# A change to a kernel

A Trainium2 kernel in raw Bass for eight cores. Each change is traced through the code before it is run; then its result is given, and at the end why.

## The inputs

The reference program's inputs, by name, type and shape, before any split over the cores:

~~~text
L0_attn_x: float32 [8, 2048, 1024]
L0_attn_Wq: float32 [1024, 1024]
L0_attn_Wk: float32 [1024, 1024]
L0_attn_Wv: float32 [1024, 1024]
L0_attn_Wo: float32 [1024, 1024]
L0_ffn_ln_gamma: float32 [1024]
L0_ffn_ln_beta: float32 [1024]
L0_ffn_fc1_q: int32 [1024, 4096]
L0_ffn_fc1_scales: float32 [8, 4096]
L0_ffn_fc1_bias: float32 [4096]
L0_ffn_fc2_q: int32 [4096, 1024]
L0_ffn_fc2_scales: float32 [32, 1024]
L0_ffn_fc2_bias: float32 [1024]
~~~

## The kernel

This version passes the check below. Parts that the changes do not touch are left out, as marked.

~~~python
import numpy as np
from contextlib import ExitStack
import concourse.bass as bass
import concourse.mybir as mybir
from concourse.bass_utils import run_bass_kernel_spmd
F32 = mybir.dt.float32
BF16 = mybir.dt.bfloat16
I32 = mybir.dt.int32
AF = mybir.ActivationFunctionType
ALU = mybir.AluOpType
P = 128
T = 2048
D = 1024
FF = 4096
TB = 512
NTB = 4
NP = 8
NU = 32
NSUB = 16
EPS_LN = 1e-5
EPS_PHI = 1e-6
EPS_DEN = 1e-6
CLIP = 32.0
V_O = 0
QB_O = 4160
KB_O = 5184
AM_O = 6208
KN_O = 7232
ST_O = 7744
TQ_O = 8264
TK_O = 8776
OS_O = 9288
PO_O = [10312, 12104]
PD_O = [13896, 16384]
WQ_O = 0
WK_O = 2048
WV_O = 4096
SG_O = 6144
WO_O = 8192
NM_O = 18432
RT_O = [8192, 12288]
PO2_O = [8192, 9984]
PD2_O = [12288, 14336]
RW_N = 19456
XD_O = [0, 4096]
XR_O = 16384
SE_O = 14336
W1_O = [0, 3584]
YO_O = [7168, 9216]
YT_O = 11264
U1_O = 13312
W2_O = [8192, 10240]
ZA_O = 12288
ZB_O = 15360
FX_O = 14336
XB_O = 15872
PR = [(0, 0), (1, 1), (4, 4), (3, 3), (5, 5), (6, 2), (2, 6)]
YQ = [(0, 0), (1, 1), (0, 1), (1, 0)]
PLAST = [None, 0, 1, 4, 3, 5, 6]
CHUNKS = [("q", 0, 0), ("k", 0, 0), ("v", 0, 0), ("v", 0, 1)]
# ... lines 61 to 65 left out
CI = {c: i for i, c in enumerate(CHUNKS)}
NCH = len(CHUNKS)
def cast_slots():
    out = {u: [] for u in range(NU)}
    for p in range(1, NP):
        s = 4 * (p - 1) + (1 if p == 1 else 0)
        out[s] += [CI["q", p, 0], CI["k", p, 0]]
        if p % 2 == 0:
            out[s + 1] += [CI["v", p // 2, 0], CI["v", p // 2, 1]]
    for j in range(8):
        out[26 + j // 2].append(CI["o", j, 0])
    return out
SPLIT = cast_slots()
NPAIR = 2 * NSUB
def prep_at(k):
    if k % 2 == 0 or k == 1:
        return 0
    return 1 if k < 28 else 2
def po_at(k):
    return 1 if k % 2 == 1 and 3 <= k < 26 else 0
def same_place(at, k):
    return max([j for j in range(k) if at(j) == at(k)], default=None)
NST = 2 * NSUB
def fin_step(g):
    return [2 * (g - 18), 2 * (g - 18) + 1] if 18 <= g < 26 else []
def z_tile(k):
    return k % 8, 1 - k // 8
def z_after(r):
    n = [0, 1, 1, 1, 2, 1, 1, 1, 2, 1, 1, 1, 2, 1]
    return range(sum(n[:r]), sum(n[:r + 1]))
def build_nc():
    nc = bass.Bass("TRN2", target_bir_lowering=False)
    def dram(nm, shape, dt=F32, kind="ExternalInput"):
        return nc.dram_tensor(nm, shape, dt, kind=kind).ap()
# ... lines 100 to 115 left out
    o_sc = dram("o_sc", [NP, NTB, P, 1024], BF16, kind="Internal")
    w1_sc = dram("w1_sc", [2 * NSUB, P, 3584], BF16, kind="Internal")
    w2_sc = dram("w2_sc", [2 * NSUB, P, 2048], BF16, kind="Internal")
    s_sc = dram("s_sc", [8, NTB, P, TB], kind="Internal")
    r_sc = dram("r_sc", [2, 4, P, 2048], kind="Internal")
    h_sc = dram("h_sc", [4, P, 7168], BF16, kind="Internal")
    es = ExitStack()
    sbuf = lambda nm, shape, dt=F32: es.enter_context(nc.sbuf_tensor(nm, shape, dt))
    sem = lambda nm: es.enter_context(nc.semaphore(nm))
    with es:
        RX = sbuf("RX", [P, 16384])
        RH = sbuf("RH", [P, 16384])
        RW = sbuf("RW", [P, RW_N])
# ... lines 129 to 134 left out
        BN = sbuf("BN", [P, 12])
        MV = sbuf("MV", [P, 32])
        AV = sbuf("AV", [P, 32])
        NW = sbuf("NW", [P, 32])
        SR = sbuf("SR", [P, 48])
        LT = sbuf("LT", [P, 32])
        DN = sbuf("DN", [P, 16])
        PS = es.enter_context(nc.psum_tensor("PS", [P, 4096], F32))
        XB = RX[:].bitcast(BF16)
        HB = RH[:].bitcast(BF16)
        WB = RW[:].bitcast(BF16)
        HI = RH[:].bitcast(I32)
        WI = RW[:].bitcast(I32)
        def rh(o, n):
            return RH[:, o:o + n]
        def rw(o, n):
            return RW[:, o:o + n]
        def rx(o, n):
            return RX[:, o:o + n]
        def bank(b, o=0, n=512):
            return PS[:, 512 * b + o:512 * b + o + n]
        def hi_t(R, tb, kt, o=0, n=512):
            a = tb * 8192 + kt * 1024 + o
            return R[:, a:a + n]
        def lo_t(R, tb, kt, o=0, n=512):
            a = tb * 8192 + kt * 1024 + 512 + o
            return R[:, a:a + n]
        def split_at(ci):
            kind, i, c = CHUNKS[ci]
            if kind == "q":
                h = 2 * (WQ_O + 1024 * (i % 2))
            elif kind == "k":
                h = 2 * (WK_O + 1024 * (i % 2))
            elif kind == "o":
                h = 2 * (WO_O + 1024 * i)
            else:
                h = 2 * WV_O + 1024 * c
                return h, h + 2048
            return h, h + 1024
        def pd(k, kind, o, n):
            at = prep_at(k)
            if at == 2:
                if kind == 0:
                    return rw(WV_O + o, n)
                return rw(WQ_O + o, n) if o < 1024 else rw(WK_O + o - 1024, n)
            if at == 1:
                return rw(PD2_O[kind] + o, n)
            return rw(PD_O[1] + o, n) if kind else rh(PD_O[0] + o, n)
        def pint(k, kind):
            at = prep_at(k)
            if at == 0 and kind == 0:
                return HI[:, PD_O[0]:PD_O[0] + 1024]
            o = [PD_O, PD2_O, [WV_O, WQ_O]][at][kind]
            return WI[:, o:o + 1024]
        def po(k, kind, o, n):
            if po_at(k):
                a = 2 * PO2_O[kind] + o
                return WB[:, a:a + n]
            a = 2 * PO_O[kind] + o
            return HB[:, a:a + n]
        def rt(b, tt):
            return rw(RT_O[b % 2] + 1024 * tt, 1024)
        def zt(H, nt, blk):
            t = 8 * (1 - blk) + nt
            if H == 0:
                return rx(512 * t, 512)
            return rx(ZA_O + 512 * t, 512) if t < 8 else rw(ZB_O + 512 * (t - 8), 512)
        def fx(e, o):
            if e < 8:
                return rx(1024 * e + o, 512)
            if e < 11:
                return rw(W1_O[0] + 1024 * (e - 8) + o, 512)
            return rh(1024 * (e - 11) + o, 512)
        def ybank(g, m):
            return (7 * g + m) % 3
        def st(j):
            return ST_O + 65 * (j % 8)
        def v_at(b, tt):
            return V_O + (4 * b + tt) * 260
# ... lines 214 to 227 left out
        pdq = [sem("pdq%d" % i) for i in range(2)]
        psm = sem("psm")
        phi = [sem("phi%d" % i) for i in range(2)]
        plo = [sem("plo%d" % i) for i in range(2)]
        pst = [[sem("pst%d%d" % (i, j)) for j in range(2)] for i in range(2)]
        qd = sem("qd")
        kd = sem("kd")
        vd = sem("vd")
        ad = sem("ad")
        ktd = sem("ktd")
        bd = sem("bd")
        cd = sem("cd")
        dd = sem("dd")
        qmn = sem("qmn")
        qln = sem("qln")
        qev = sem("qev")
        kmn = sem("kmn")
        kln = sem("kln")
        kev = sem("kev")
        vev = sem("vev")
        kne = sem("kne")
        aev = sem("aev")
        sev = sem("sev")
        nev = sem("nev")
        ohi = sem("ohi")
        olo = sem("olo")
        ost = [sem("ost%d" % i) for i in range(2)]
        orl = [sem("orl%d" % i) for i in range(NTB)]
        wod = sem("wod")
        wev = sem("wev")
        sst = [sem("sst%d" % i) for i in range(2)]
        hrl = sem("hrl")
        hxl = [sem("hxl%d" % i) for i in range(2)]
        hsb = sem("hsb")
        hxr = sem("hxr")
        hxh = sem("hxh")
        h2x = sem("h2x")
        h2s = sem("h2s")
        hmu = sem("hmu")
        htm = sem("htm")
        hhi = sem("hhi")
        hlo = sem("hlo")
        hos = sem("hos")
        hrd = [sem("hrd%d" % i) for i in range(7)]
        w1l = [sem("w1l%d" % i) for i in range(2)]
        w2l = [sem("w2l%d" % i) for i in range(2)]
        ypd = sem("ypd")
        ycp = sem("ycp")
        yad = sem("yad")
        ysl = sem("ysl")
        yhi = sem("yhi")
        yop = sem("yop")
        zd = sem("zd")
        zev = sem("zev")
        zxl = sem("zxl")
        zxa = sem("zxa")
        fpl = sem("fpl")
        fpg = sem("fpg")
        fpo = sem("fpo")
        fps = sem("fps")
        fxl = [sem("fxl%d" % i) for i in range(16)]
# ... lines 289 to 293 left out
        LDC = 16 * 6
        block = es.enter_context(nc.Block())
        @block.sync
        def _(sync):
            def load_x_rows(b):
                for tt in range(4):
                    if b >= 2:
                        sync.wait_ge(thd, 8 * (b - 1))
                    r = 4 * b + tt
                    sync.dma_start(out=rt(b, tt), in_=x_in[r * P:(r + 1) * P, :]
                                   ).then_inc(xnl[r], 16)
            def load_chunk(ci):
                kind, i, c = CHUNKS[ci]
                if ci >= 2:
                    sync.wait_ge(wlo, ci - 1)
                src = {"q": wq, "k": wk, "v": wv, "o": wo}[kind]
                sync.dma_start(out=rw(SG_O + 1024 * (ci % 2), 1024),
                               in_=src[i][:, 1024 * c:1024 * c + 1024]
                               ).then_inc(wsl[ci % 2], 16)
# ... lines 313 to 328 left out
            def keep_prep(k):
                for kind in range(2):
                    sync.wait_ge(plo[kind], k + 1)
                    dst, n = [(w1_sc, 3584), (w2_sc, 2048)][kind]
                    sync.dma_start(out=dst[k], in_=po(k, kind, 0, n)
                                   ).then_inc(pst[kind][k % 2], 16)
# ... lines 335 to 349 left out
            for u in range(NU):
# ... lines 351 to 361 left out
                if u < 28:
                    sync.wait_ge(olo, u + 1)
                    sync.dma_start(out=o_sc[p, b],
                                   in_=HB[:, 2 * OS_O + 1024 * (u % 2):
                                          2 * OS_O + 1024 * (u % 2) + 1024]
                                   ).then_inc(ost[u % 2], 16)
                if p == 7:
                    sync.wait_ge(kd, 28 + b + 1)
                    sync.wait_ge(ost[b % 2], 16 * ((24 + b) // 2 + 1))
                    sync.dma_start(
                        out=XB[:, b * 8192:b * 8192 + 7 * 1024]
                        .rearrange("r (p w) -> r p w", p=7),
                        in_=o_sc[0:7, b].rearrange("p r w -> r p w")
                    ).then_inc(orl[b], 16)
            keep_prep(NPAIR - 1)
            def load_h(n):
                H, k = divmod(n, 4)
                if k == 0:
                    if H == 0:
                        for kind in range(2):
                            sync.wait_ge(plo[kind], NPAIR)
                        sync.wait_ge(dd, NU)
                        sync.wait_ge(st2, 48)
                    else:
                        sync.wait_ge(hmu, 4)
                    for j in range(3):
                        sync.dma_start(
                            out=rw(XR_O + 1024 * j, 1024),
                            in_=st_sc[j:j + 1, 1024 * H:1024 * H + 1024]
                            .partition_broadcast(P)).then_inc(hrl, 16)
                if n == 0:
                    sync.wait_ge(kd, NU)
                elif n == 1:
                    sync.wait_ge(vd, 64)
                    sync.wait_ge(wlo, NCH)
                else:
                    sync.wait_ge(hlo, n - 1)
                d = XD_O[n % 2]
                src = xt.rearrange("(j k r) t -> k r j t", j=2, k=4)[k]
                t = 1024 * H
                sync.dma_start(out=rw(d + 512, 1024).rearrange("r (j t) -> r j t", j=2),
                               in_=src[:, :, t:t + 512]).then_inc(hxl[n % 2], 16)
                sync.dma_start(out=rw(d, 3072).rearrange("r (j w) -> r j w", j=2)[:, :, 0:512],
                               in_=src[:, :, t + 512:t + 1024]).then_inc(hxl[n % 2], 16)
            def keep_2x(n):
                H, k = divmod(n, 4)
                sync.wait_ge(h2x, n + 1)
                sync.dma_start(out=r_sc[H, k], in_=rw(XD_O[n % 2] + 2048, 2048)
                               ).then_inc(h2s, 16)
            def load_w1(g):
                o = 2 * W1_O[g % 2]
                i = 2 * (g % NSUB)
                sync.dma_start(out=WB[:, o:o + 7168].rearrange("r (c w) -> r c w", c=2),
                               in_=w1_sc[i:i + 2].rearrange("c r w -> r c w")
                               ).then_inc(w1l[g % 2], 16)
            load_h(0)
            load_h(1)
            keep_2x(0)
            for n in range(8):
                if n + 1 < 8:
                    keep_2x(n + 1)
                if n >= 4:
                    sync.wait_ge(hlo, n + 1)
                    sync.dma_start(out=h_sc[n - 4], in_=XB[:, 0:7168]).then_inc(hos, 16)
                if n + 2 < 8:
                    load_h(n + 2)
                if n >= 6:
                    for j in range(2):
                        sync.wait_ge(pst[0][j], 16 * (NPAIR // 2))
                    load_w1(n - 6)
            def load_w2(g):
                o = 2 * W2_O[g % 2]
                i = 2 * (g % NSUB)
                sync.dma_start(out=XB[:, o:o + 4096].rearrange("r (c w) -> r c w", c=2),
                               in_=w2_sc[i:i + 2].rearrange("c r w -> r c w")
                               ).then_inc(w2l[g % 2], 16)
            def load_2x(H, k):
                nt, blk = z_tile(k)
                if 16 * H + k >= 1:
                    sync.wait_ge(zxa, 16 * H + k)
                o = 512 * (2 * blk + nt // 4)
                sync.dma_start(out=rh(XB_O, 512), in_=r_sc[H, nt % 4][:, o:o + 512]
                               ).then_inc(zxl, 16)
            def load_fp(f):
                nt, blk = z_tile(f)
                if f >= 1:
                    sync.wait_ge(fps, 16 * f)
                sync.dma_start(out=rh(FX_O, 512), in_=xt[nt * P:nt * P + P, TB * blk:TB * blk + TB]
                               ).then_inc(fpl, 16)
                sync.dma_start(out=rh(FX_O + 512, 512), in_=s_sc[nt, blk]).then_inc(fpl, 16)
            def keep_fp(f):
                nt, blk = z_tile(f)
                sync.wait_ge(fpo, f + 1)
                sync.dma_start(out=outt[nt * P:nt * P + P, TB * blk:TB * blk + TB],
                               in_=rh(FX_O, 512)).then_inc(fps, 16)
            def load_last(e):
                nt, blk = z_tile(e)
                sync.dma_start(out=fx(e, 0),
                               in_=xt[nt * P:nt * P + P, 1024 + TB * blk:1024 + TB * blk + TB]
                               ).then_inc(fxl[e], 16)
                sync.dma_start(out=fx(e, 512), in_=s_sc[nt, 2 + blk]).then_inc(fxl[e], 16)
            for j in range(2):
                sync.wait_ge(pst[1][j], 16 * (NPAIR // 2))
            sync.wait_ge(h2s, 16 * 8)
            sync.wait_ge(wod, 32)
            load_w2(0)
            load_w2(1)
            for g in range(NST):
                H, i = divmod(g, NSUB)
                if 4 <= i < 12:
                    load_2x(H, 2 * (i - 4))
                    load_2x(H, 2 * (i - 4) + 1)
                if g == NSUB:
                    for j in range(2):
                        sync.wait_ge(sst[j], 16 * 16)
                for f in fin_step(g):
                    load_fp(f)
                    keep_fp(f)
                if g == NSUB - 1:
                    sync.wait_ge(hos, 16 * 4)
                    for m in range(7):
                        sync.wait_ge(ypd, 7 * g + m + 1)
                        o = 512 * PR[m][1]
                        for lo in range(2):
                            sync.dma_start(
                                out=HB[:, 0:4 * 7168].rearrange("r (k w) -> r k w", k=4)[
                                    :, :, o + 3584 * lo:o + 3584 * lo + 512],
                                in_=h_sc[:, :, o + 3584 * lo:o + 3584 * lo + 512]
                                .rearrange("k r w -> r k w")).then_inc(hrd[m], 16)
                if 1 <= g < NST - 1:
                    sync.wait_ge(zd, 16 * g)
                    load_w2(g + 1)
                if g + 2 < NST:
                    sync.wait_ge(ypd, 7 * (g + 1))
                    load_w1(g + 2)
                if g == NST - 3:
                    sync.wait_ge(fps, 16 * 16)
                    for e in range(8):
                        load_last(e)
                if g == NST - 2:
                    sync.wait_ge(ypd, 7 * (g + 1))
                    for e in range(8, 11):
                        load_last(e)
            sync.wait_ge(ypd, 7 * NST)
            for e in range(11, 16):
                load_last(e)
            for e in range(16):
                nt, blk = z_tile(e)
                if e in (13, 15):
                    sync.wait_ge(oed, e // 2 - 5)
                else:
                    sync.wait_ge(oev, 14 if e == 14 else e + 1)
                sync.dma_start(out=outt[nt * P:nt * P + P, 1024 + TB * blk:1024 + TB * blk + TB],
                               in_=zt(1, nt, blk)).then_inc(fst, 16)
# ... lines 516 to 518 left out
        def _(gpsimd):
            def split_lo(ci):
                h, l = split_at(ci)
                gpsimd.wait_ge(whi, ci + 1)
                gpsimd.tensor_tensor(WB[:, l:l + 1024], rw(SG_O + 1024 * (ci % 2), 1024),
                                     WB[:, h:h + 1024], ALU.subtract).then_inc(wlo, 1)
            def p_sums(k):
                a = lambda o: pd(k, 0, o, 256)
                gpsimd.wait_ge(pdq[0], k + 1)
                gpsimd.tensor_tensor(a(1024), a(0), a(768), ALU.add)
                gpsimd.tensor_tensor(a(1536), a(256), a(0), ALU.subtract)
                gpsimd.drain()
                gpsimd.tensor_tensor(a(1280), a(1024), a(256), ALU.subtract)
                gpsimd.drain()
                gpsimd.tensor_tensor(a(1792), a(512), a(1280), ALU.subtract).then_inc(psm, 1)
            def p_lo(k):
                for kind in range(2):
                    gpsimd.wait_ge(phi[kind], k + 1)
                    o, n = [(256, 1792), (0, 1024)][kind]
                    gpsimd.tensor_tensor(po(k, kind, n, n), pd(k, kind, o, n), po(k, kind, 0, n),
                                         ALU.subtract).then_inc(plo[kind], 1)
            def h_sub(n):
                d = XD_O[n % 2]
                gpsimd.wait_ge(hxl[n % 2], 32 * (n // 2 + 1))
                gpsimd.wait_ge(hrl, 48 * (n // 4 + 1))
                a = rw(d + 512, 1024).rearrange("r (j t) -> r j t", j=2)
                b = rw(d, 3072).rearrange("r (j w) -> r j w", j=2)[:, :, 0:512]
                for j, t in ((0, a), (1, b)):
                    m = rw(XR_O + 512 * j, 512).unsqueeze(1).broadcast_to([P, 2, TB])
                    gpsimd.tensor_tensor(t, t, m, ALU.subtract).then_inc(hsb, 1)
            def h_op(n, lo):
                R, o = (HB, 7168 * n) if n < 4 else (XB, 0)
                return R[:, o + 3584 * lo:o + 3584 * lo + 3584]
            def h_lo(n):
                gpsimd.wait_ge(hhi, n + 1)
                gpsimd.tensor_tensor(h_op(n, 1)[:, 1536:3584], rw(XD_O[n % 2] + 2048, 2048),
                                     h_op(n, 0)[:, 1536:3584], ALU.subtract).then_inc(hlo, 1)
            for ci in range(4):
                split_lo(ci)
            for u in range(NU):
                if u >= 1:
                    p_lo(u - 1)
                for ci in SPLIT[u]:
                    split_lo(ci)
                p_sums(u)
                if u == 3:
                    gpsimd.wait_ge(rst, 4)
                    with nc.allow_non_contiguous_dma(reason="token statistics to rows"):
                        for k in range(3):
                            gpsimd.dma_start(
                                out=st_sc[k].rearrange("(i r) -> r i", r=P),
                                in_=SR[:, 16 * k:16 * k + 16]).then_inc(st2, 16)
            p_lo(NU - 1)
            h_sub(0)
            h_sub(1)
            for n in range(8):
                h_lo(n)
                if n + 2 < 8:
                    h_sub(n + 2)
            def y_lo(g, q):
                i, blk = YQ[q]
                y = 2 * YO_O[g % 2] + 1024 * (2 * i + blk)
                gpsimd.wait_ge(yhi, 4 * g + q + 1)
                gpsimd.tensor_tensor(WB[:, y + 512:y + 1024], rw(YT_O + 512 * q, 512),
                                     WB[:, y:y + 512], ALU.subtract).then_inc(yop, 1)
            for g in range(NST):
                y_lo(g, 0)
                for f in fin_step(g):
# ... lines 587 to 589 left out
                    gpsimd.wait_ge(fpl, 32 * (f + 1))
                    gpsimd.tensor_tensor(z, z, rh(FX_O + 512, 512), ALU.mult)
                    gpsimd.drain()
                    gpsimd.tensor_tensor(rh(FX_O, 512), rh(FX_O, 512), z, ALU.add
                                         ).then_inc(fpo, 1)
                for q in range(1, 4):
# ... lines 596 to 602 left out
        def _(vector):
            def newton(y, a, t, out):
                vector.tensor_tensor(t, y, y, ALU.mult)
                vector.drain()
                vector.tensor_tensor(t, t, a, ALU.mult)
                vector.drain()
                vector.tensor_scalar(t, t, -0.5, 1.5, ALU.mult, ALU.add)
                vector.drain()
                vector.tensor_tensor(out, t, y, ALU.mult)
                vector.drain()
            def row_sums(b, tt):
                i = 4 * b + tt
                vector.wait_ge(xnl[i], 16)
                xn = rt(b, tt)
                vector.bn_stats(BN[:, 0:6], xn[:, 0:512])
                vector.bn_stats(BN[:, 6:12], xn[:, 512:1024])
                vector.drain()
                vector.bn_aggr(MV[:, 2 * i:2 * i + 2], BN[:])
                vector.drain()
            def row_vars(b):
                mv = MV[:, 8 * b:8 * b + 8].rearrange("r (i k) -> r i k", k=2)
                a = AV[:, 8 * b:8 * b + 8]
                vector.tensor_scalar_add(a[:, 0:4].unsqueeze(2), mv[:, :, 1:2], EPS_LN)
                vector.drain()
                vector.scalar_tensor_tensor(a[:, 4:8].unsqueeze(2), a[:, 0:4].unsqueeze(2),
                                            EPS_LN, mv[:, :, 1:2], ALU.mult, ALU.add)
                vector.tensor_copy(SR[:, 4 * b:4 * b + 4].unsqueeze(2), mv[:, :, 0:1])
                vector.drain()
                vector.engine_nop().then_inc(lst, 1)
# ... lines 632 to 645 left out
            def row_stats(b):
                for tt in range(4):
                    row_sums(b, tt)
                row_vars(b)
                row_norm(b)
            def x_lo(b):
                for kt in range(8):
                    vector.wait_ge(xhi, 8 * b + kt + 1)
                    vector.tensor_tensor(lo_t(XB, b, kt), bank(6 + kt % 2), hi_t(XB, b, kt),
                                         ALU.subtract).then_inc(xlo, 1)
            def p_dequant(k, kind):
                vector.wait_ge(pql[kind][k % 2], 32 * (k // 2 + 1))
                vector.scalar_tensor_tensor(pd(k, kind, 0, 1024), pint(k, kind), -128.0,
                                            pd(k, kind, 1024, 1024), ALU.add, ALU.mult
                                            ).then_inc(pdq[kind], 1)
            def min_q(u):
                vector.wait_ge(qd, u + 1)
                vector.tensor_scalar_min(rh(TQ_O, 512), bank(0), CLIP).then_inc(qmn, 1)
            def max_q(u):
                vector.wait_ge(qln, u + 1)
                if u >= 2:
                    vector.wait_ge(cd, 2 * (u - 2) + 2)
                vector.scalar_tensor_tensor(
                    rh(QB_O + 512 * (u % 2), 512), rh(TQ_O, 512), EPS_PHI, bank(0),
                    ALU.add, ALU.max).then_inc(qev, 1)
            def min_k(u):
                vector.wait_ge(kd, u + 1)
                vector.tensor_scalar_min(rh(TK_O, 512), bank(1), CLIP).then_inc(kmn, 1)
            def max_k(u):
                vector.wait_ge(kln, u + 1)
                if u >= 2:
                    vector.wait_ge(ktd, u - 1)
                vector.scalar_tensor_tensor(
                    rh(KB_O + 512 * (u % 2), 512), rh(TK_O, 512), EPS_PHI, bank(1),
                    ALU.add, ALU.max).then_inc(kev, 1)
            def masks(u):
                if u >= 1:
                    vector.wait_ge(cd, 2 * u)
                for i in range(2):
                    vector.wait_ge(ad, 2 * u + i + 1)
                    vector.tensor_tensor(rh(AM_O + 512 * i, 512), bank(3 + i), mask[:],
                                         ALU.mult).then_inc(aev, 1)
            def states(u):
                b = u % 4
                for c in range(4):
# ... lines 691 to 696 left out
                    for h in range(2):
# ... lines 698 to 700 left out
                        if j == 1:
                            vector.tensor_copy(new, src)
                        else:
                            vector.tensor_tensor(new, RH[r0:r1, st(j - 1):st(j - 1) + 65],
                                                 src, ALU.add)
# ... lines 706 to 728 left out
            def o_parts(u):
                p, b = divmod(u, 4)
                if p == 7:
                    return hi_t(XB, b, 7), lo_t(XB, b, 7)
                o = 2 * OS_O + 1024 * (u % 2)
                return HB[:, o:o + 512], HB[:, o + 512:o + 1024]
            def o_lo(u):
                h, l = o_parts(u)
                vector.wait_ge(ohi, u + 1)
                vector.tensor_tensor(l, bank(5), h, ALU.subtract).then_inc(olo, 1)
            def h_unit(n):
                k = n % 4
                d = XD_O[n % 2]
                a = rw(d + 512, 1024).rearrange("r (j t) -> r j t", j=2)
                b = rw(d, 3072).rearrange("r (j w) -> r j w", j=2)[:, :, 0:512]
                for j, t in ((0, a), (1, b)):
                    vector.wait_ge(hsb, 2 * n + j + 1)
                    m = rw(XR_O + 1024 + 512 * j, 512).unsqueeze(1).broadcast_to([P, 2, TB])
                    inst = vector.scalar_tensor_tensor(
                        rw(d + 2048 + 1024 * j, 1024).rearrange("r (j t) -> r j t", j=2),
                        t, 2.0, m, ALU.mult, ALU.mult)
                    if j == 1:
                        inst.then_inc(h2x, 1)
                vector.drain()
                for j, t in ((0, a), (1, b)):
                    m = rw(XR_O + 2048 + 512 * j, 512).unsqueeze(1).broadcast_to([P, 2, TB])
                    inst = vector.tensor_tensor(t, t, m, ALU.mult)
                    if j == 1:
                        inst.then_inc(hmu, 1)
                vector.drain()
                for j in range(2):
                    kt = k + 4 * j
                    h = rw(d + 1024 * j, 1024)
                    inst = vector.tensor_scalar(h, h, gs[:, kt:kt + 1], bs[:, kt:kt + 1],
                                                ALU.mult, ALU.add)
                inst.then_inc(hxr, 1)
                R, o = (HB, 7168 * n) if n < 4 else (XB, 0)
                vector.wait_ge(hxh, n + 1)
                vector.tensor_tensor(R[:, o + 3584:o + 5120], rw(d + 512, 1536), R[:, o:o + 1536],
                                     ALU.subtract)
                vector.wait_ge(h2s, 16 * (n + 1))
                vector.tensor_tensor(rw(d + 2048, 512), rw(d, 512), rw(d + 512, 512),
                                     ALU.subtract)
                vector.tensor_tensor(rw(d + 3072, 512), rw(d + 1536, 512), rw(d, 512),
                                     ALU.subtract)
                vector.drain()
                vector.tensor_tensor(rw(d + 2560, 512), rw(d + 1536, 512), rw(d + 2048, 512),
                                     ALU.subtract)
                vector.drain()
                vector.tensor_tensor(rw(d + 3584, 512), rw(d + 1024, 512), rw(d + 2560, 512),
                                     ALU.subtract).then_inc(htm, 1)
            vector.memset(rh(V_O, 4160).rearrange("r (g e) -> r g e", e=65)[:, :, 64:65], 1.0)
            row_stats(0)
            x_lo(0)
            row_stats(1)
            vector.wait_ge(ldc, LDC)
            min_q(0)
            max_q(0)
            min_k(0)
            max_k(0)
            x_lo(1)
            row_stats(2)
            for u in range(NU):
                nu = u + 1
                masks(u)
                if nu < NU:
                    min_q(nu)
# ... lines 796 to 818 left out
            def z_add(s, k):
                H = s // NSUB
# ... lines 821 to 824 left out
                vector.wait_ge(zd, zi + 1)
                if s % NSUB == 0:
                    if zi == 0:
                        vector.wait_ge(hos, 16 * 4)
                    vector.tensor_scalar(z, src, 1.0, b2s[:, nt:nt + 1], ALU.mult, ALU.add
                                         ).then_inc(zev, 1)
                else:
                    vector.wait_ge(zev, zi - 15)
                    vector.tensor_tensor(z, src, z, ALU.add).then_inc(zev, 1)
            def y_sum(g, a):
                m = [1, 2, 3, 4, 3, 5, 6][a]
                q = {0: 0, 4: 1, 5: 2, 6: 3}
                with_ = [0, 0, 1, 1, 2, 3, 2][a]
                to = rw(YT_O + 512 * q[a], 512) if a in q else rw(
                    U1_O + 512 * {1: 1, 2: 3, 3: 2}[a], 512)
                vector.wait_ge(ypd, 7 * g + m + 1)
                if with_ == 0:
                    vector.wait_ge(ycp, g + 1)
                else:
                    vector.wait_ge(yad, 7 * g + [None, 2, 4, 3][with_])
                if g >= 1:
                    if a in q:
                        vector.wait_ge(yop, 4 * g - 4 + q[a] + 1)
                    else:
                        vector.wait_ge(yad, 7 * g)
                vector.tensor_tensor(to, bank(ybank(g, m)), rw(U1_O + 512 * with_, 512), ALU.add
                                     ).then_inc(yad, 1)
            def add_2x(H, k):
                nt, blk = z_tile(k)
                vector.wait_ge(zxl, 16 * (16 * H + k + 1))
                vector.drain()
                vector.tensor_tensor(zt(H, nt, blk), zt(H, nt, blk), rh(XB_O, 512), ALU.add
                                     ).then_inc(zxa, 1)
                vector.drain()
            def g_mul(e):
                nt, blk = z_tile(e)
                z = zt(1, nt, blk)
                vector.wait_ge(gsi, e + 1)
                vector.wait_ge(fxl[e], 32)
                vector.tensor_tensor(z, z, fx(e, 512), ALU.mult).then_inc(gmu, 1)
                if e in (13, 15):
                    vector.wait_ge(gmu, e + 1)
                    vector.tensor_tensor(z, z, fx(e, 0), ALU.add).then_inc(oed, 1)
            for g in range(NST):
                for r in range(14):
# ... lines 870 to 872 left out
                    if g >= 1:
                        for k in z_after(r):
                            z_add(g - 1, k)
                    if 4 <= g % NSUB < 12 and r in (5, 11):
                        add_2x(g // NSUB, 2 * (g % NSUB - 4) + r // 6)
            for k in range(16):
                z_add(NST - 1, k)
# ... lines 880 to 884 left out
        def _(scalar):
            def split_hi(ci):
# ... lines 887 to 900 left out
                scalar.wait_ge(wsl[ci % 2], 16 * (ci // 2 + 1))
                scalar.copy(WB[:, h:h + 1024], rw(SG_O + 1024 * (ci % 2), 1024)
                            ).then_inc(whi, 1)
            def root(b):
                scalar.wait_ge(lst, b + 1)
                scalar.activation(LT[:, 8:16], AV[:, 8 * b:8 * b + 8], AF.Ln)
                scalar.drain()
                scalar.activation(LT[:, 0:8], LT[:, 8:16], AF.Exp, scale=-0.5
                                  ).then_inc(lse, 1)
            def x_hi(b):
                for kt in range(8):
                    scalar.wait_ge(thd, 8 * b + kt + 1)
                    scalar.copy(hi_t(XB, b, kt), bank(6 + kt % 2)).then_inc(xhi, 1)
            def p_hi(k):
                j = same_place(po_at, k)
                for kind in range(2):
                    if kind == 0:
                        scalar.wait_ge(psm, k + 1)
                    else:
                        scalar.wait_ge(pdq[1], k + 1)
                    if j is not None:
# ... lines 922 to 924 left out
                    o, n = [(256, 1792), (0, 1024)][kind]
                    scalar.copy(po(k, kind, 0, n), pd(k, kind, o, n)).then_inc(phi[kind], 1)
            def soft(done, tmp, at, u, landed):
                scalar.wait_ge(done, u + 1)
                scalar.activation(rh(at, 512), rh(at, 512), AF.Exp)
                scalar.drain()
                scalar.activation(rh(at, 512), rh(at, 512), AF.Ln, bias=1.0
                                  ).then_inc(landed, 1)
            def v_out(v, tt):
                g, b = divmod(v, 4)
                scalar.wait_ge(vd, 4 * v + tt + 1)
                if g >= 1:
                    scalar.wait_ge(cd, 2 * (8 * (g - 1) + 4 + b + 1))
                scalar.copy(rh(v_at(b, tt), 260).rearrange("r (h e) -> r h e", e=65)[:, :, 0:64],
                            bank(2, 0, 256).rearrange("r (h e) -> r h e", e=64)
                            ).then_inc(vev, 1)
            def k_rows(u):
                scalar.wait_ge(ktd, u + 1)
                if u >= 1:
                    scalar.wait_ge(bd, 2 * u)
                scalar.copy(rh(KN_O, 512), bank(5)).then_inc(kne, 1)
            def o_hi(u):
                p, b = divmod(u, 4)
                scalar.wait_ge(dd, u + 1)
                if p == 7:
                    h = hi_t(XB, b, 7)
                else:
                    if u >= 2:
                        scalar.wait_ge(ost[u % 2], 16 * (u // 2))
                    o = 2 * OS_O + 1024 * (u % 2)
                    h = HB[:, o:o + 512]
                scalar.copy(h, bank(5)).then_inc(ohi, 1)
            def wo_out(i):
                scalar.wait_ge(wod, i + 1)
                if i < 2:
                    scalar.wait_ge(plo[0], NPAIR - 1)
                else:
                    scalar.wait_ge(sst[i % 2], 16 * (i // 2))
                scalar.copy(rh(SE_O + 512 * (i % 2), 512), bank(i % 4)).then_inc(wev, 1)
            def s_keep(i):
                tb, jt = divmod(i, 8)
                scalar.wait_ge(wev, i + 1)
                scalar.dma_start(out=s_sc[jt, tb], in_=rh(SE_O + 512 * (i % 2), 512)
                                 ).then_inc(sst[i % 2], 16)
            def h_x(n):
                scalar.wait_ge(hxr, n + 1)
                if n == 0:
                    scalar.wait_ge(cd, 2 * NU)
                    scalar.wait_ge(sev, NU)
                    scalar.wait_ge(qev, NU)
                    scalar.wait_ge(kev, NU)
                    scalar.wait_ge(nev, NU)
                    for j in range(2):
                        scalar.wait_ge(ost[j], 16 * 14)
                        for kind in range(2):
                            scalar.wait_ge(pst[kind][j], 16 * (NPAIR // 2))
                if n == 4:
                    scalar.wait_ge(wod, 8)
                if n >= 5:
                    scalar.wait_ge(hos, 16 * (n - 4))
                R, o = (HB, 7168 * n) if n < 4 else (XB, 0)
                scalar.copy(R[:, o:o + 1536], rw(XD_O[n % 2] + 512, 1536)).then_inc(hxh, 1)
            def h_t(n):
                R, o = (HB, 7168 * n) if n < 4 else (XB, 0)
                scalar.wait_ge(htm, n + 1)
                scalar.copy(R[:, o + 1536:o + 3584], rw(XD_O[n % 2] + 2048, 2048)).then_inc(hhi, 1)
            root(0)
            split_hi(0)
            split_hi(1)
            x_hi(0)
            root(1)
            split_hi(2)
            split_hi(3)
            soft(qmn, 0, TQ_O, 0, qln)
            soft(kmn, 0, TK_O, 0, kln)
            x_hi(1)
            for tt in range(4):
                v_out(0, tt)
                if tt == 1:
                    root(2)
            for u in range(NU):
                nu = u + 1
                nv = nu < NU and (nu // 4) % 2 == 0
                v = 4 * (nu // 8) + nu % 4
                if nv:
                    v_out(v, 0)
                k_rows(u)
                if nv:
                    v_out(v, 1)
                if nu < NU:
                    soft(qmn, 0, TQ_O, nu, qln)
                if nv:
                    v_out(v, 2)
                for ci in SPLIT[u]:
# ... lines 1019 to 1039 left out
            def copy_p(g):
                scalar.wait_ge(ypd, 7 * g + 1)
                if g >= 1:
                    scalar.wait_ge(yad, 7 * (g - 1) + 2)
                scalar.copy(rw(U1_O, 512), bank(ybank(g, 0))).then_inc(ycp, 1)
            def y_silu(g, q):
                i, blk = YQ[q]
                t = rw(YT_O + 512 * q, 512)
                f = 2 * (g % NSUB) + i
                y = 2 * YO_O[g % 2] + 1024 * (2 * i + blk)
                scalar.wait_ge(yad, 7 * g + [1, 5, 6, 7][q])
# ... lines 1051 to 1054 left out
                if g == 0 and q == 0:
                    scalar.wait_ge(hlo, 8)
                scalar.copy(WB[:, y:y + 512], t).then_inc(yhi, 1)
            for g in range(NST):
                copy_p(g)
                y_silu(g, 0)
                for f in fin_step(g):
                    nt, blk = z_tile(f)
                    z = zt(0, nt, blk)
                    scalar.wait_ge(zxa, 16)
                    scalar.wait_ge(zev, 16 * NSUB)
                    scalar.activation(z, z, AF.Silu, scale=0.5).then_inc(fpg, 1)
                for q in range(1, 4):
# ... lines 1068 to 1076 left out
        def _(tensor):
            def mm3(out, lh, ll, rh_, rl, start, stop):
                tensor.matmul(out, lh, rh_, start=start, stop=False)
                tensor.matmul(out, lh, rl, start=False, stop=False)
                return tensor.matmul(out, ll, rh_, start=False, stop=stop)
            def proj_q(u, half):
# ... lines 1083 to 1089 left out
                for kt in range(4 * half, 4 * half + 4):
                    inst = mm3(bank(0), WB[:, w + 128 * kt:w + 128 * kt + 128],
                               WB[:, w + 1024 + 128 * kt:w + 1024 + 128 * kt + 128],
                               hi_t(XB, b, kt), lo_t(XB, b, kt),
                               start=(kt == 0), stop=(kt == 7))
                if half == 1:
                    inst.then_inc(qd, 1)
            def proj_k(u, half):
# ... lines 1098 to 1104 left out
                for kt in range(4 * half, 4 * half + 4):
                    inst = mm3(bank(1), WB[:, w + 128 * kt:w + 128 * kt + 128],
                               WB[:, w + 1024 + 128 * kt:w + 1024 + 128 * kt + 128],
                               hi_t(XB, b, kt), lo_t(XB, b, kt),
                               start=(kt == 0), stop=(kt == 7))
                if half == 1:
                    inst.then_inc(kd, 1)
            def proj_v(v, tt):
# ... lines 1113 to 1118 left out
                for kt in range(8):
                    inst = mm3(bank(2, 0, 256), hi_t(XB, b, kt, 128 * tt, 128),
                               lo_t(XB, b, kt, 128 * tt, 128),
                               WB[:, w + 256 * kt:w + 256 * kt + 256],
                               WB[:, w + 2048 + 256 * kt:w + 2048 + 256 * kt + 256],
                               start=(kt == 0), stop=(kt == 7))
                inst.then_inc(vd, 1)
            def scores(u):
# ... lines 1127 to 1142 left out
                for c in range(4):
                    inst = tensor.transpose(bank(5, 128 * c, 128), rh(k + 128 * c, 128), ident[:])
                inst.then_inc(ktd, 1)
            def state_steps(u):
# ... lines 1147 to 1152 left out
                for c in range(4):
                    if not (b == 3 and c == 3):
                        inst = tensor.matmul(
                            bank(6 + c // 2, 130 * (c % 2), 130), rh(KN_O + 128 * c, 128),
                            rh(v_at(b, c) + 130 * (p % 2), 130), start=True, stop=True)
                    if c % 2 == 1:
                        inst.then_inc(bd, 1)
                    if b == 3 and c == 2:
                        pass
            def outputs(u):
# ... lines 1163 to 1166 left out
                for c in range(4):
                    first = b == 0 and c == 0
                    for h in range(2):
                        inst = tensor.matmul(
                            bank(6 + h, 65 * c, 65), rh(AM_O + 512 * h + 128 * c, 128),
                            rh(v_at(b, c) + 130 * (p % 2) + 65 * h, 65),
                            start=True, stop=first)
                    for h in range(2):
# ... lines 1175 to 1183 left out
            def turn(u):
                tensor.wait_ge(nev, u + 1)
                for c in range(4):
                    inst = tensor.transpose(bank(5, 128 * c, 128), rw(NM_O + 128 * c, 128),
                                            ident[:])
                inst.then_inc(dd, 1)
            def wo_mm(i, half):
                tb, jt = divmod(i, 8)
                if half == 0:
                    tensor.wait_ge(wlo, CI["o", jt, 0] + 1)
                    tensor.wait_ge(orl[tb], 16)
                    tensor.wait_ge(olo, 28 + tb + 1)
                    if i == 0:
                        tensor.wait_ge(qev, NU)
# ... lines 1198 to 1201 left out
                    elif i == 3:
                        tensor.wait_ge(aev, 2 * NU)
                    else:
                        tensor.wait_ge(wev, i - 3)
                w = 2 * (WO_O + 1024 * jt)
                for kt in range(4 * half, 4 * half + 4):
                    inst = mm3(bank(i % 4), WB[:, w + 128 * kt:w + 128 * kt + 128],
                               WB[:, w + 1024 + 128 * kt:w + 1024 + 128 * kt + 128],
                               hi_t(XB, tb, kt), lo_t(XB, tb, kt),
                               start=(kt == 0), stop=(kt == 7))
                if half == 1:
                    inst.then_inc(wod, 1)
            def turn_x(b):
                tensor.wait_ge(hrw, 4 * b + 4)
                for kt in range(8):
                    if 8 * b + kt >= 2:
                        tensor.wait_ge(xlo, 8 * b + kt - 1)
                    for tt in range(4):
                        inst = tensor.transpose(
                            bank(6 + kt % 2, 128 * tt, 128),
                            rt(b, tt)[:, 128 * kt:128 * kt + 128], ident[:])
                    inst.then_inc(thd, 1)
# ... lines 1224 to 1232 left out
            for u in range(NU):
# ... lines 1234 to 1236 left out
                if nu < NU:
                    proj_q(nu, 0)
                else:
                    wo_mm(0, 0)
                if nv:
# ... lines 1242 to 1245 left out
                if nu < NU:
                    proj_q(nu, 1)
                else:
                    wo_mm(0, 1)
                state_steps(u)
                if nu < NU:
                    proj_k(nu, 0)
                else:
                    wo_mm(1, 0)
                if nv:
# ... lines 1256 to 1259 left out
                if nu < NU:
                    proj_k(nu, 1)
                else:
                    wo_mm(1, 1)
                turn(u)
# ... lines 1265 to 1269 left out
            def y_half(g, r):
# ... lines 1271 to 1274 left out
                if r % 2 == 0:
                    h, n = divmod(7 * g + m - 3, 7)
                    if h < 0:
                        if m == 0:
                            tensor.wait_ge(wev, 32)
                    elif n == 0:
                        tensor.wait_ge(ycp, h + 1)
                    else:
                        tensor.wait_ge(yad, 7 * h + PLAST[n] + 1)
                    if g == NSUB:
                        tensor.wait_ge(hrd[m], 32)
                w = 2 * W1_O[g % 2]
                for k in range(2 * (r % 2), 2 * (r % 2) + 2):
# ... lines 1288 to 1291 left out
                    inst = mm3(bank(ybank(g, m)), WB[:, a:a + 128],
                               WB[:, a + 1792:a + 1792 + 128],
                               HB[:, x:x + 512], HB[:, x + 3584:x + 3584 + 512],
                               start=(k == 0), stop=(k == 3))
                if r % 2 == 1:
                    inst.then_inc(ypd, 1)
            def z_mm(s, k):
# ... lines 1299 to 1307 left out
                for i in range(2):
                    a = 2 * W2_O[s % 2] + 2048 * i + 128 * nt
                    y = 2 * YO_O[s % 2] + 1024 * (2 * i + blk)
                    inst = mm3(bank(3 + zi % 5), XB[:, a:a + 128], XB[:, a + 1024:a + 1024 + 128],
                               WB[:, y:y + 512], WB[:, y + 512:y + 1024],
                               start=(i == 0), stop=(i == 1))
# ... lines 1314 to 1323 left out
def _maskw():
    import ml_dtypes
    tril = (np.arange(P)[:, None] <= np.arange(P)[None, :])
    return np.concatenate([tril] * 4, axis=1).astype(ml_dtypes.bfloat16)
_BUILT = {}
_QUAD = ((1, 0), (0, 0), (0, 1), (1, 1))
def _w1_parts(a, rows):
    a = a.reshape(2, 2, 2, rows, NSUB, 2, P)
    a = np.stack([a[j, :, :, :, :, i] for i, j in _QUAD])
    return a.transpose(4, 1, 3, 0, 2, 5).reshape(NSUB, 2, rows, 1024)
def _prep(w1, w2, rows):
    return np.ascontiguousarray(np.stack([w1.reshape(NPAIR, rows, 1024),
                                          w2.reshape(NPAIR, rows, 1024)]))
# ... lines 1337 to 1342 left out
    def by_rows(w, n):
        w = f32(w).reshape(D // n, n, 8, P)
        return np.ascontiguousarray(w.transpose(0, 3, 2, 1).reshape(D // n, P, 8 * n))
# ... lines 1346 to 1366 left out
~~~

## The check

Each version is built for the chip and then run in the instruction-level simulator with its race detector on. The run must end, and the outputs must be finite and agree with the reference within bounds. A version can fail by a data race, a semaphore race, a deadlock, NaN or inf, wrong values, a read of memory that it has not written, or a refusal by the build. The simulator fills memory that was never written with NaN and refuses most reads of bytes that still belong to an earlier tile.

## Change 1, to the kernel above

~~~diff
--- before.py
+++ after.py
@@ -255,7 +255,7 @@
         orl = [sem("orl%d" % i) for i in range(NTB)]
         wod = sem("wod")
         wev = sem("wev")
-        sst = [sem("sst%d" % i) for i in range(2)]
+        sst = [sem("sst%d" % i) for i in range(4)]
         hrl = sem("hrl")
         hxl = [sem("hxl%d" % i) for i in range(2)]
         hsb = sem("hsb")
@@ -422,7 +422,8 @@
                     keep_2x(n + 1)
                 if n >= 4:
                     sync.wait_ge(hlo, n + 1)
-                    sync.dma_start(out=h_sc[n - 4], in_=XB[:, 0:7168]).then_inc(hos, 16)
+                    sync.dma_start(out=h_sc[n - 4], in_=XB[:, 7168 * (n % 2):7168 * (n % 2) + 7168]
+                                   ).then_inc(hos, 16)
                 if n + 2 < 8:
                     load_h(n + 2)
                 if n >= 6:
@@ -468,12 +469,12 @@
             load_w2(1)
             for g in range(NST):
                 H, i = divmod(g, NSUB)
+                if g == 4:
+                    for j in range(4):
+                        sync.wait_ge(sst[j], 16 * 8)
                 if 4 <= i < 12:
                     load_2x(H, 2 * (i - 4))
                     load_2x(H, 2 * (i - 4) + 1)
-                if g == NSUB:
-                    for j in range(2):
-                        sync.wait_ge(sst[j], 16 * 16)
                 for f in fin_step(g):
                     load_fp(f)
                     keep_fp(f)
@@ -547,7 +548,7 @@
                     m = rw(XR_O + 512 * j, 512).unsqueeze(1).broadcast_to([P, 2, TB])
                     gpsimd.tensor_tensor(t, t, m, ALU.subtract).then_inc(hsb, 1)
             def h_op(n, lo):
-                R, o = (HB, 7168 * n) if n < 4 else (XB, 0)
+                R, o = (HB, 7168 * n) if n < 4 else (XB, 7168 * (n % 2))
                 return R[:, o + 3584 * lo:o + 3584 * lo + 3584]
             def h_lo(n):
                 gpsimd.wait_ge(hhi, n + 1)
@@ -762,7 +763,7 @@
                     inst = vector.tensor_scalar(h, h, gs[:, kt:kt + 1], bs[:, kt:kt + 1],
                                                 ALU.mult, ALU.add)
                 inst.then_inc(hxr, 1)
-                R, o = (HB, 7168 * n) if n < 4 else (XB, 0)
+                R, o = (HB, 7168 * n) if n < 4 else (XB, 7168 * (n % 2))
                 vector.wait_ge(hxh, n + 1)
                 vector.tensor_tensor(R[:, o + 3584:o + 5120], rw(d + 512, 1536), R[:, o:o + 1536],
                                      ALU.subtract)
@@ -956,16 +957,16 @@
                 scalar.copy(h, bank(5)).then_inc(ohi, 1)
             def wo_out(i):
                 scalar.wait_ge(wod, i + 1)
-                if i < 2:
+                if i < 4:
                     scalar.wait_ge(plo[0], NPAIR - 1)
                 else:
-                    scalar.wait_ge(sst[i % 2], 16 * (i // 2))
-                scalar.copy(rh(SE_O + 512 * (i % 2), 512), bank(i % 4)).then_inc(wev, 1)
+                    scalar.wait_ge(sst[i % 4], 16 * (i // 4))
+                scalar.copy(rh(SE_O + 512 * (i % 4), 512), bank(i % 4)).then_inc(wev, 1)
             def s_keep(i):
                 tb, jt = divmod(i, 8)
                 scalar.wait_ge(wev, i + 1)
-                scalar.dma_start(out=s_sc[jt, tb], in_=rh(SE_O + 512 * (i % 2), 512)
-                                 ).then_inc(sst[i % 2], 16)
+                scalar.dma_start(out=s_sc[jt, tb], in_=rh(SE_O + 512 * (i % 4), 512)
+                                 ).then_inc(sst[i % 4], 16)
             def h_x(n):
                 scalar.wait_ge(hxr, n + 1)
                 if n == 0:
@@ -980,12 +981,14 @@
                             scalar.wait_ge(pst[kind][j], 16 * (NPAIR // 2))
                 if n == 4:
                     scalar.wait_ge(wod, 8)
-                if n >= 5:
-                    scalar.wait_ge(hos, 16 * (n - 4))
-                R, o = (HB, 7168 * n) if n < 4 else (XB, 0)
+                if n == 5:
+                    scalar.wait_ge(wod, 16)
+                if n >= 6:
+                    scalar.wait_ge(hos, 16 * (n - 5))
+                R, o = (HB, 7168 * n) if n < 4 else (XB, 7168 * (n % 2))
                 scalar.copy(R[:, o:o + 1536], rw(XD_O[n % 2] + 512, 1536)).then_inc(hxh, 1)
             def h_t(n):
-                R, o = (HB, 7168 * n) if n < 4 else (XB, 0)
+                R, o = (HB, 7168 * n) if n < 4 else (XB, 7168 * (n % 2))
                 scalar.wait_ge(htm, n + 1)
                 scalar.copy(R[:, o + 1536:o + 3584], rw(XD_O[n % 2] + 2048, 2048)).then_inc(hhi, 1)
             root(0)
~~~

### Trace

1. The hunks, in order.
 - `sst` grows from two semaphores to four.
 - `h_sc[n - 4]` is now read from `XB[:, 7168 * (n % 2):...]`, two slots of RX instead of one; `hos` remains one semaphore.
 - The sync queue's wait on `sst` moves from `g == NSUB` (two semaphores, 256 each) to `g == 4` (four, 128 each), ahead of `load_2x`.
 - `h_op`, `h_unit`, `h_x` and `h_t` take offset `7168 * (n % 2)` in XB for n of 4 to 7.
 - `wo_out` and `s_keep` use four slots at `SE_O + 512 * (i % 4)`; the `plo` wait covers i < 4.
 - `h_x` drops `hos >= 16*(n-4)` for n >= 5. It adds `wod >= 16` at n = 5 and `hos >= 16*(n-5)` for n >= 6.

2. Counts of `sst`. `s_keep(i)` runs for i of 0 to 31, so each of the four semaphores receives 8 DMAs, or 128. The wait at g = 4 asks for `16 * 8` = 128. `wo_out(4)` asks for `sst[0]` 16, `wo_out(17)` for `sst[1]` 64, `wo_out(31)` for `sst[3]` 112. Can two DMAs on one of these semaphores be in flight together? `s_keep(i + 4)` needs `wev >= i + 5`, which follows `wo_out(i + 4)`, which waited for the full count of all earlier DMAs of that slot. Only one is in flight per semaphore, so these waits are sound.

3. Bytes of the SE slots. `SE_O` = 14336, so the slots start at 14336, 14848, 15360 and 15872, and the last ends at 16384, the width of RH. The h operands in HB end at 4 × 7168 = 28672 bf16 elements, or word 14336, below slot 0. The prep area `PD_O[0]` covers words 13896 to 15944 and now meets slots 2 and 3 also. Its last user is k = 30, since `prep_at(31)` is 2. `plo[0] >= 31` implies that `p_lo(30)` has finished reading it, and i < 4 covers the first use of all four slots.

4. Slots 2 and 3 against later users. `FX_O` is 14336 to 15360 and `XB_O` is 15872 to 16384. Slot 3 now equals the `XB_O` area. `load_2x` first writes there at g = 4, and the sync queue first meets `if g == 4:` with its `sst[j], 16 * 8` waits. All stores have then finished reading. `load_fp` first runs at g = 18, later on the same queue. The moved wait therefore protects both areas.

5. The XB slots. Even n uses bf16 elements 0 to 7168, odd n uses 7168 to 14336. The block for tb = 0 is 0 to 8192 and tb = 1 is 8192 to 16384. n = 4 needs tb = 0 consumed: `wod >= 8`. n = 5 touches both blocks: `wod >= 16` covers i of 0 to 15. The `W2_O` area starts at word 8192, or bf16 element 16384, beyond the slots. Z accumulation begins at RX word 0, after `vector.wait_ge(hos, 16 * 4)` for zi = 0, the total of all four stores. The reload into HB also waits for `hos` 64. Those two waits use the complete total.

6. Could `h_x(5)` with `wod >= 16` block the scalar queue ahead of the evacuations it needs? `wo_mm(15)` needs `wev >= 12`, so `wo_out(11)` must come earlier on the scalar queue. The interleaving is in left-out lines, so that possibility stays undecided. The printed lines do not show a cycle.

7. All writers and readers agree on an offset. `h_x`, `h_t`, `h_unit`, `h_op` and the store all use `7168 * (n % 2)`: n = 4 gives 0, n = 5 gives 7168, n = 6 gives 0, n = 7 gives 7168. For n < 4 HB is unchanged.

8. Slot reuse and `hos`. In the old form, `h_x(5)` waited for `hos >= 16`. Store 1 needs `hlo >= 6`, which needs `h_x(5)`, so only store 0 could feed that wait. The same held for the rest: one store was in flight at a time.
 In the new form the scalar order is `h_x(5)` without any `hos` wait, then `h_t(5)`, then `h_x(6)` with `hos >= 16`. Store 0 is issued after `hlo >= 5`; store 1 after `hlo >= 6`. Does anything hold store 1 back until store 0 has landed? `hlo` 6 comes from `h_lo(5)`, which waits on `hhi >= 6`, from `h_t(5)`, which waits on `htm`. None of these reads `hos`.

9. The sync queue between the two stores. After store 0 come `load_h(6)`, which waits `hlo >= 5`, and then `keep_2x(6)`, which waits `h2x >= 7`. That count comes from the front of `h_unit(6)`, before its wait on `hxh`, and requires `hxl[0]` at 128, the loads of n = 6. Thus store 1 is issued after the n = 6 loads have landed. Could that stand for store 0's completion? Those loads were issued after store 0 on the same queue, but the Trainium skill states that DMA completion is not FIFO per issuing engine. The loads signal `hxl[0]`, and their arrival says nothing about `hos`. `keep_2x(6)` signals `h2s`, likewise separate. Nothing orders store 0's completion before store 1's issue.

10. Consequence at `h_x(6)`. The wait needs 16 on `hos` while store 0 and store 1 may both be in flight and both add to it. The wait means store 0 has finished reading slot 0, yet increments of store 1 can meet it. The Trainium skill describes exactly this for two DMAs in flight on one semaphore: an early partial count from the later one can fill the count of the earlier. Then the scalar copy of n = 6 would overwrite slot 0 under store 0's read.

11. The same at n = 7: `hos >= 32` stands for stores 0 and 1, but store 2 is issued after `hlo >= 7`, which comes after `h_t(6)` and before `h_x(7)` need have passed. Store 2 is not ordered behind that wait either, so its increments can also help reach 32. The two-slot change made the stores overlap but left them on one semaphore, while `sst` was widened to one semaphore per slot.

12. Other passing semaphores do not settle this differently: `hrd` is per m, `fxl` per e, `orl` per b, and `h2s` is serialised because `h_unit` waits for `h2s >= 16 * (n + 1)` before a further `h2x`. Only `hos` now has intermediate waits with more than one DMA outstanding.

13. Weighing. The SE slots, the moved `sst` wait, the XB extents and the totals on `hos` close. The scalar interleaving in left-out lines remains a small risk of a hang. The fault in steps 8 to 11 is structural: a wait on `hos` at n = 6 that increments of different stores can satisfy. It also implies a possible overwrite of slot 0, but the ambiguous wait is what a detector meets first. The forecast is a semaphore race on `hos`, reported at store 1's increment or at the wait in `h_x(6)`.

Verdict before the run: it fails with a semaphore race (chance of passing: 8 in 100).

### Result

The version passed the check. It also gave the right result on a Trainium2 chip.

## Why change 1 passed

A near version failed with a data race:

~~~text
RaceCondition: Single-core race (core 0)
WRITE(RH) without proper synchronization with prior op READ(RH) that updates sst3 to 128, but this WRITE only waited on sst3 >= 112. Both are SDMA packets (numbered per (queue, engine) ring, over the whole run, in the order their producers registered them): prior is packets on HWDGE queue of Activation (qActDynamicHW) engines 0,1,2,3,4,5,6,7,8,9,10,11,12,13,14,15 (#31 on engine 0); current is packets on HWDGE queue of SP (qSPDynamicHW) engines 0,1,2,3,4,5,6,7,8,9,10,11,12,13,14,15 (#323 on engine 0): different DMA queues, and nothing but a waited semaphore orders packets across queues. Remedy: [cut]
[cut]
~~~

From that version to this one:

~~~diff
--- before.py
+++ after.py
@@ -470,10 +470,10 @@
             for g in range(NST):
                 H, i = divmod(g, NSUB)
+                if g == 4:
+                    for j in range(4):
+                        sync.wait_ge(sst[j], 16 * 8)
                 if 4 <= i < 12:
                     load_2x(H, 2 * (i - 4))
                     load_2x(H, 2 * (i - 4) + 1)
-                if g == NSUB:
-                    for j in range(4):
-                        sync.wait_ge(sst[j], 16 * 8)
                 for f in fin_step(g):
                     load_fp(f)
~~~

Two places could have broken. First, SE slot 3 starts at word 14336 + 3 × 512 = 15872, which is `XB_O`. `load_2x` first writes there at g = 4, so `sync.wait_ge(sst[j], 16 * 8)` must stand before it. The near version had that wait only at `g == NSUB`. Its message shows a write to RH on the SP queue against an Activation-queue read that takes `sst3` to 128, with only 112 waited; the read is the eighth on `sst3`, so `s_keep(31)`, and between it and `g == NSUB` only `load_2x` writes those words from the SP queue. The old two slots ended at 15360, below `XB_O`, so there the wait at `NSUB` sufficed.

Second, `hos` is one semaphore for stores now held in two slots. Store 1 follows `keep_2x(6)`, whose `h2x >= 7` comes from `h_unit(6)`, after `h_sub(6)` waited for `hxl[0]` at 128. The n = 6 loads were queued after store 0 on the same SP queue, and all are 128-partition transfers on the same 16 engines. The Trainium skill (DMA page) says that a completion increment is strongly ordered behind every earlier write from its engine. A full `hxl[0]` therefore implies store 0's 16 increments. `keep_2x(7)` likewise separates stores 1 and 2. No run isolates this second chain.

The trace in hindsight. Step 9 went wrong: "their arrival says nothing about `hos`". It took the rule that completion is not FIFO per issuing engine without its condition. The page's example is a later k = 1 DMA against an earlier k = 16 one. Here `h_sc[n - 4]` and the loads of `load_h(6)` both have 128 partitions outermost, so k = 16 for both. Each engine's load increment lands after its earlier store increment. Step 9 had already found the wait on `hxl[0]` at 128; carrying it engine by engine would have shown store 0 finished before store 1 is issued.

Steps 10 and 11 fall with it: `hos` is already 16, then 32, before the next store can add to it. Step 12's claim of more than one outstanding store at those waits is also false, and so is step 13's forecast of a semaphore race on `hos`, which rests on these steps. Store 3 can overlap store 2, but only the total 64 is waited for after that. Step 4 was right, and the near version's message confirms it.

To carry over. When buffering is widened but a DMA semaphore stays shared, check whether a full wait on a later DMA of the same queue and the same 16 engines already proves the earlier one complete. Also place a moved wait before the first write into any area that the added slots now overlap.
